# Ordering of the early layer-norm statistics in the Vector engine's tail of the last graph-attention layer

A Trainium2 kernel in raw Bass, reviewed for correctness before it was run.

## The reference

~~~python
import numpy as np
import jax
import jax.numpy as jnp
def _softmax(x, axis=-1):
    return jax.nn.softmax(x, axis=axis)
def _gelu(x):
    return jax.nn.gelu(x, approximate=True)
def _silu(x):
    return jax.nn.silu(x)
def _sigmoid(x):
    return jax.nn.sigmoid(x)
def _layernorm(x, axis=-1, eps=1e-05):
    m = jnp.mean(x, axis=axis, keepdims=True)
    v = jnp.var(x, axis=axis, keepdims=True)
    return (x - m) / jnp.sqrt(v + eps)
def _scatter_add(tgt, idx, src, axis=0):
    return tgt.at[idx].add(src)
def _segment_sum(src, seg, n):
    return jax.ops.segment_sum(src, seg, n)
kernel_name = 'mk_gnn_resnorm_d4_gnn_r8_0a070f'
def setup_inputs(seed: int=0):
    np.random.seed(seed)
    _w = jnp.asarray
    def _rec_inputs():
        import jax
        import jax.numpy as jnp
        _gk = jax.random.key(seed)
        x = -0.0002928 + 1 * jax.random.normal(jax.random.fold_in(_gk, 1), (1024, 512), jnp.float32)
        src = jax.random.randint(jax.random.fold_in(_gk, 2), (16384,), 0, 1024, jnp.int32)
        dst = jnp.minimum((1024 * jax.random.uniform(jax.random.fold_in(_gk, 3), (16384,)) ** 2.0).astype(jnp.int32), 8191)
        _o = jnp.argsort(dst, stable=True)
        src = src[_o]
        dst = dst[_o]
        return (x, src, dst)
    x, src, dst = _rec_inputs()
    def _L0_gnn_setup():
        import jax, jax.numpy as jnp
        import numpy as np
        N = 1024
        D = 512
        E = 32768
        STEPS = 3
        key = jax.random.key(seed)
        k1, k2, k3 = jax.random.split(key, 3)
        x = jax.random.normal(k1, (N, D), dtype=jnp.float32)
        edge_index = jax.random.randint(k2, (2, E), 0, N, dtype=jnp.int32)
        W = jax.random.normal(k3, (D, D), dtype=jnp.float32) / np.sqrt(D)
        b = jnp.zeros((D,), dtype=jnp.float32)
        diffusion_weights = jnp.ones((STEPS + 1,), dtype=jnp.float32) / (STEPS + 1)
        return {'x': x, 'edge_index': edge_index, 'W': W, 'b': b, 'diffusion_weights': diffusion_weights}
    _L0_gnn_all = _L0_gnn_setup()
    _L0_gnn_in = {k: v for k, v in _L0_gnn_all.items() if k in ('W', 'b', 'diffusion_weights')}
    del _L0_gnn_all
    def _L1_gnn_setup():
        import jax, jax.numpy as jnp
        import numpy as np
        N_SRC = 6250
        N_EDGES = 18750
        D_IN = 512
        D_OUT = 512
        key = jax.random.key(seed)
        k1, k2, k3, k4, k5 = jax.random.split(key, 5)
        src_h = jax.random.normal(k1, (N_SRC, D_IN), dtype=jnp.float32)
        W = jax.random.normal(k2, (D_OUT, D_IN), dtype=jnp.float32) * (1.0 / np.sqrt(D_IN))
        b = jax.random.normal(k3, (D_OUT,), dtype=jnp.float32) * 0.01
        src_idx = jax.random.randint(k4, (N_EDGES,), 0, N_SRC, dtype=jnp.int64) if jax.config.jax_enable_x64 else jax.random.randint(k4, (N_EDGES,), 0, N_SRC, dtype=jnp.int32)
        dst_idx = jax.random.randint(k5, (N_EDGES,), 0, N_SRC, dtype=src_idx.dtype)
        return {'src_h': src_h, 'W': W, 'b': b, 'src_idx': src_idx, 'dst_idx': dst_idx, 'n_dst': N_SRC}
    _L1_gnn_all = _L1_gnn_setup()
    _L1_gnn_in = {k: v for k, v in _L1_gnn_all.items() if k in ('W', 'b')}
    del _L1_gnn_all
    def _L2_gnn_setup():
        import jax, jax.numpy as jnp
        import numpy as np
        N = 6250
        IN_CH = 512
        OUT_CH = 512
        DEG = 32
        E = N * DEG
        key = jax.random.key(seed)
        kx, kwc, kwn, kb, ke = jax.random.split(key, 5)
        x = jax.random.normal(kx, (N, IN_CH), dtype=jnp.float32)
        bound = 1.0 / np.sqrt(IN_CH)
        wc = jax.random.uniform(kwc, (IN_CH, OUT_CH), minval=-bound, maxval=bound, dtype=jnp.float32)
        wn = jax.random.uniform(kwn, (IN_CH, OUT_CH), minval=-bound, maxval=bound, dtype=jnp.float32)
        bias = jax.random.uniform(kb, (OUT_CH,), minval=-bound, maxval=bound, dtype=jnp.float32)
        src = jnp.repeat(jnp.arange(N, dtype=jnp.int64), DEG)
        dst = jax.random.randint(ke, (E,), 0, N, dtype=jnp.int64)
        edge_index = jnp.stack([src, dst], axis=0)
        return {'x': x, 'wc': wc, 'wn': wn, 'bias': bias, 'edge_index': edge_index}
    _L2_gnn_all = _L2_gnn_setup()
    _L2_gnn_in = {k: v for k, v in _L2_gnn_all.items() if k in ('wc', 'wn', 'bias')}
    del _L2_gnn_all
    def _L3_gnn_setup():
        import jax, jax.numpy as jnp
        import numpy as np
        N, E, H, D_IN, D_PRIME = (6250, 100000, 8, 512, 64)
        def _segment_softmax(scores, seg, num_segments):
            smax = jax.ops.segment_max(scores, seg, num_segments=num_segments)
            ex = jnp.exp(scores - smax[seg])
            denom = jax.ops.segment_sum(ex, seg, num_segments=num_segments)
            return ex / denom[seg]
        key = jax.random.key(seed)
        ks = jax.random.split(key, 6)
        x = jax.random.normal(ks[0], (N, D_IN), dtype=jnp.float32)
        edge_index = jax.random.randint(ks[1], (2, E), 0, N)
        Ws = jax.random.normal(ks[2], (H, D_IN, D_PRIME), dtype=jnp.float32) * 0.05
        Wb = jax.random.normal(ks[3], (H, D_PRIME), dtype=jnp.float32) * 0.05
        a_w = jax.random.normal(ks[4], (H, 2 * D_PRIME), dtype=jnp.float32) * 0.05
        a_b = jax.random.normal(ks[5], (H,), dtype=jnp.float32) * 0.05
        return dict(x=x, edge_index=edge_index, Ws=Ws, Wb=Wb, a_w=a_w, a_b=a_b)
    _L3_gnn_all = _L3_gnn_setup()
    _L3_gnn_in = {k: v for k, v in _L3_gnn_all.items() if k in ('Ws', 'Wb', 'a_w', 'a_b')}
    del _L3_gnn_all
    return {'x': x, 'src': src, 'dst': dst, 'L0_gnn_W': _L0_gnn_in['W'], 'L0_gnn_b': _L0_gnn_in['b'], 'L0_gnn_diffusion_weights': _L0_gnn_in['diffusion_weights'], 'L1_gnn_W': _L1_gnn_in['W'], 'L1_gnn_b': _L1_gnn_in['b'], 'L2_gnn_wc': _L2_gnn_in['wc'], 'L2_gnn_wn': _L2_gnn_in['wn'], 'L2_gnn_bias': _L2_gnn_in['bias'], 'L3_gnn_Ws': _L3_gnn_in['Ws'], 'L3_gnn_Wb': _L3_gnn_in['Wb'], 'L3_gnn_a_w': _L3_gnn_in['a_w'], 'L3_gnn_a_b': _L3_gnn_in['a_b']}
def reference(x, src, dst, L0_gnn_W, L0_gnn_b, L0_gnn_diffusion_weights, L1_gnn_W, L1_gnn_b, L2_gnn_wc, L2_gnn_wn, L2_gnn_bias, L3_gnn_Ws, L3_gnn_Wb, L3_gnn_a_w, L3_gnn_a_b):
    import jax
    import jax.numpy as jnp
    def _L0_gnn_ref(x, edge_index, W, b, diffusion_weights):
        import jax, jax.numpy as jnp
        import numpy as np
        N = 1024
        D = 512
        E = 32768
        STEPS = 3
        h = x @ W + b
        row, col = (edge_index[0], edge_index[1])
        adj = jnp.zeros((N, N), dtype=h.dtype)
        adj = adj.at[row, col].set(1.0)
        adj = adj.at[col, row].set(1.0)
        adj = adj + jnp.eye(N, dtype=h.dtype)
        row_sum = adj.sum(axis=1, keepdims=True)
        adj = adj / jnp.maximum(row_sum, 1.0)
        out = diffusion_weights[0] * h
        cur = h
        for i in range(STEPS):
            cur = adj @ cur
            out = out + diffusion_weights[i + 1] * cur
        return jax.nn.relu(out)
    def _L1_gnn_ref(src_h, W, b, src_idx, dst_idx, n_dst):
        import jax, jax.numpy as jnp
        import numpy as np
        N_SRC = 6250
        N_EDGES = 18750
        D_IN = 512
        D_OUT = 512
        msgs = src_h[src_idx]
        agg = jax.ops.segment_sum(msgs, dst_idx, num_segments=n_dst)
        return agg @ W.T + b
    def _L2_gnn_ref(x, wc, wn, bias, edge_index):
        import jax, jax.numpy as jnp
        import numpy as np
        N = 6250
        IN_CH = 512
        OUT_CH = 512
        DEG = 32
        E = N * DEG
        alpha = x @ wc
        beta = x @ wn
        src, dst = (edge_index[0], edge_index[1])
        sums = jax.ops.segment_sum(beta[dst], src, num_segments=x.shape[0])
        counts = jax.ops.segment_sum(jnp.ones_like(src, dtype=beta.dtype), src, num_segments=x.shape[0])
        gamma = sums / counts[:, None]
        return alpha + gamma + bias
    def _L3_gnn_ref(x, edge_index, Ws, Wb, a_w, a_b):
        import jax, jax.numpy as jnp
        import numpy as np
        N, E, H, D_IN, D_PRIME = (6250, 100000, 8, 512, 64)
        def _segment_softmax(scores, seg, num_segments):
            smax = jax.ops.segment_max(scores, seg, num_segments=num_segments)
            ex = jnp.exp(scores - smax[seg])
            denom = jax.ops.segment_sum(ex, seg, num_segments=num_segments)
            return ex / denom[seg]
        v_src, v_tgt = (edge_index[0], edge_index[1])
        n = x.shape[0]
        outs = []
        for h in range(Ws.shape[0]):
            Wx = x @ Ws[h] + Wb[h]
            d = Wx.shape[-1]
            s = Wx[v_tgt] @ a_w[h, :d] + Wx[v_src] @ a_w[h, d:] + a_b[h]
            s = jax.nn.leaky_relu(s, negative_slope=0.2)
            alpha = _segment_softmax(s, v_tgt, n)
            outs.append(jax.ops.segment_sum(alpha[:, None] * Wx[v_src], v_tgt, num_segments=n))
        return jnp.stack(outs, axis=1).reshape(n, -1)
    edge_index = jnp.stack([src, dst])
    x = _layernorm(x + _L0_gnn_ref(x, edge_index, L0_gnn_W, L0_gnn_b, L0_gnn_diffusion_weights), axis=-1)
    x = _layernorm(x + _L1_gnn_ref(x, L1_gnn_W, L1_gnn_b, src, dst, 1024), axis=-1)
    x = _layernorm(x + _L2_gnn_ref(x, L2_gnn_wc, L2_gnn_wn, L2_gnn_bias, edge_index), axis=-1)
    x = _layernorm(x + _L3_gnn_ref(x, edge_index, L3_gnn_Ws, L3_gnn_Wb, L3_gnn_a_w, L3_gnn_a_b), axis=-1)
    return x
_drawn_inputs = setup_inputs
def setup_inputs(seed=0):
    import zlib
    import numpy as np
    out = dict(_drawn_inputs(seed))
    spreads = {'L0_gnn_b': (0.0, 0.1), 'L0_gnn_diffusion_weights': (0.25, 0.6)}
    factors = {'L1_gnn_b': 8.0, 'L3_gnn_a_b': 8.0}
    for name, (base, spread) in spreads.items():
        noise = np.random.default_rng([zlib.crc32(name.encode()), seed]).standard_normal(out[name].shape)
        drawn = base * np.exp(spread * noise) if base else spread * noise
        out[name] = jnp.asarray(drawn.astype(out[name].dtype))
    for name, factor in factors.items():
        out[name] = (out[name] * factor).astype(out[name].dtype)
    return out
~~~

## The kernel before

This version failed with a data race:

~~~text
RaceCondition: Single-core race (core 0)
READ(xcur) without proper synchronization with prior op WRITE(xcur) which is DVE instruction #530, but this READ is only synchronized with DVE instructions through #529.
Prior Instruction I-8752 : DVE TensorTensor wait:S[att_in]>=11 out=[dt.float32@xcur_set+320:[[4096, 128], [512, 8], [1, 64]]] in=[dt.float32@xcur_set+320:[[4096, 128], [512, 8], [1, 64]], dt.float32@c32_set+6793:[[8192, 128], [65, 8], [1, 64]]] op=AluOpType.add  update:S[att_in]++1
Current Instruction I-8753 : DVE BNStats out=[dt.float32@early_set:[[256, 128], [1, 6]]] in=[dt.float32@xcur_set:[[4096, 128], [1, 384]]]  update:S[st8_in]++1
~~~

Parts that the change does not touch are left out, as marked.

~~~python
from contextlib import ExitStack
import concourse.bass as bass
from concourse import mybir
from concourse.alu_op_type import AluOpType as ALU
F32 = mybir.dt.float32
F16 = mybir.dt.float16
BF16 = mybir.dt.bfloat16
I32 = mybir.dt.int32
ACT = mybir.ActivationFunctionType
AX = mybir.AxisListType.X
P = 128
N = 1024
D = 512
E = 16384
NT = N // P
KT = D // P
HALF = 512
H = 8
DH = D // H
STEPS = 3
EPS = 1e-5
SLOPE = 0.2
GROUP = 256
NG = E // GROUP
NC = GROUP // P
QC = 4
NQ = E // (QC * P)
WIN0 = 10
KEYS = NT * (NQ - 1 + WIN0)
RING = 3
WINDOW_BANKS = (0, 1, 6, 7)
WSCALE = 64.0
ASCALE = 1.0 / 32
EXACT = 2048.0
YW = 2 * (DH + 1)
OS = 9
VMAX, WXMAX = 3.5, 120.0
QMAX, QMIN = 8e6, 1e-30
LN16 = 2.772588722239781
CA = 2
HT = NT // 2 - 1
VCOL = 32
BSCALE = 64.0
BASE_IN, LO_IN, HI_IN, REL_IN, F_LO_IN, NEG_IN, PLACE_IN, BAD_IN, F_KEY_IN = range(3, 12)
BIG = 2.0 ** 40
HALVES = H // 4
CZ, AHEAD = 4, 4
DENSE_BANK = (6, 7, 0, 1, 2, 3, 4, 5, 6, 7, 0, 1, 6, 7, 0, 1)
DENSE_BEFORE = {8: 0, 9: 1, 10: 2, 11: 3, 12: 8, 13: 9, 14: 10, 15: 11}
EARLY = 4
LAST_BANKS = ((0, 3), (3, 6), (6, NT))
def window(q):
    return q + WIN0
def build(nc, x, xT, src, dst, W0, b0, dw, W1T, b1, wc, wn, b2, W3, W3T, b3, b3T, aw, ab, out):
    with ExitStack() as ctx:
        def sb(name, shape, dt):
            return ctx.enter_context(nc.sbuf_tensor(name, shape, dt))
        def sem(name):
            return ctx.enter_context(nc.semaphore(name))
        ps = ctx.enter_context(nc.psum_tensor("ps", [P, NT, HALF], F32))
# ... lines 61 to 70 left out
        WS = 4 * 2 * KT * D
# ... lines 72 to 80 left out
        SLOT = {"W0": 0, "W1": 1, "wc": 2, "wn": 3, "W3": 0}
# ... lines 82 to 90 left out
        OW = OS * (DH + 1)
# ... lines 92 to 164 left out
        u_rows = nc.dram_tensor("u_rows", (H, N), F32).ap()
# ... lines 166 to 180 left out
        T, EX, PR = (tep[:, 2 * i:2 * i + 2, :] for i in range(3))
# ... lines 182 to 187 left out
        S = Semaphores()
# ... lines 189 to 245 left out
        SMALL = 16 * 10
# ... lines 247 to 850 left out
        def _(dve):
# ... lines 852 to 936 left out
            with dve.If(flag(dve, 0)):
# ... lines 938 to 942 left out
                CHUNKS = NC * NG
# ... lines 944 to 1094 left out
            dve.memset(qc[:, :, NT:OS], 1.0).then_inc(S["qz"], 1)
            dve.wait_ge(S["wm_in"], NT)
            dve.wait_ge(S["nv_in"], NT + 2)
            dve.tensor_reduce(lim[:, 1:2], wm[:], AX, ALU.max).then_inc(S["lim_a"], 1)
            dve.tensor_reduce(lim[:, 2:3], vb[:].rearrange("p t h -> p (t h)"), AX, ALU.max, apply_absolute_value=True).then_inc(S["lim_a"], 1)
            dve.wait_ge(S["lim_a"], 2)
            ts(lim[:, 0:1], lim[:, 1:2], 1 / WXMAX, None, ALU.mult).then_inc(S["lim_a"], 1)
            dve.wait_ge(S["lim_a"], 3)
            stt(lim[:, 0:1], lim[:, 2:3], 1 / (VMAX * BIG), lim[:, 0:1], ALU.mult, ALU.max).then_inc(S["lim_a"], 1)
            dve.wait_ge(S["q_in"], 1)
            dve.wait_ge(S["qz"], 1)
            dve.wait_ge(S["lim_a"], 4)
            dve.tensor_reduce(lim[:, 1:2], qc[:].rearrange("p h t -> p (h t)"), AX, ALU.max).then_inc(S["lim_a"], 1)
            dve.tensor_reduce(lim[:, 3:4], qc[:].rearrange("p h t -> p (h t)"), AX, ALU.min).then_inc(S["lim_a"], 1)
            dve.wait_ge(S["lim_a"], 6)
            stt(lim[:, 0:1], lim[:, 1:2], 1 / QMAX, lim[:, 0:1], ALU.mult, ALU.max).then_inc(S["lim_a"], 1)
            ts(lim[:, 2:3], lim[:, 3:4], QMIN, None, ALU.is_lt).then_inc(S["lim_a"], 1)
            dve.wait_ge(S["lim_a"], 8)
            stt(lim[:, 0:1], lim[:, 2:3], 2.0, lim[:, 0:1], ALU.mult, ALU.max).then_inc(S["lim_in"], 1)
            dve.wait_ge(S["lim_done"], 1)
            link(dve.tensor_reduce(lim[0:1, 1:2], ps[0:1, 3, P:2 * P], AX, ALU.max))
            link(stt(lim[0:1, 2:3], f_flag[:, 1:2], 1 / EXACT, lim[0:1, 1:2], ALU.mult, ALU.max))
            ts(flags[:, 2:3], lim[0:1, 2:3], 1.0, None, ALU.is_gt).then_inc(S["mode"], 1)
            dve.wait_ge(S["mode"], 1)
            with dve.If(flag(dve, 2)):
                dve.wait_ge(S["y_lo"], NT + 2)
                dve.wait_ge(S["u_kept"], 16)
                dve.wait_ge(S["uv_done"], 1)
                ts(z0, uv[0:H], 1 / WSCALE, crow[:, 0:1], ALU.mult, ALU.add).then_inc(S["uv_in"], 1)
                dve.wait_ge(S["uv_in"], 1)
                glinks = [0]
                def glink(ins):
                    glinks[0] += 1
                    ins.then_inc(S["glink"], 1)
                    dve.wait_ge(S["glink"], glinks[0])
                glink(ts(vrow, uv[VCOL:VCOL + H], 1 / WSCALE, None, ALU.mult))
                glink(dve.tensor_reduce(crow[:, 1:2], vrow, AX, ALU.min))
                ts(wrow, vrow, crow[:, 1:2], 1.0, ALU.subtract, ALU.add).then_inc(S["w_row"], 1)
                dve.wait_ge(S["w_done"], 1)
                wcol = vc[:, 0, :]
                glink(dve.tensor_copy(wcol, ps[:, 0, 0:NT * H]))
                with dve.Fori(0, H) as h:
                    dve.wait_ge(S["most_free"], h + 1)
                    dve.memset(most, 0.0).then_inc(S["most_a"], 1)
                    for j in range(NT):
                        dve.wait_ge(S["most_a"], h * (2 * NT + 1) + (2 * j + 1))
                        ts(seen, c32[:, j, :], 1.0, wcol[:, bass.ds(j * H + h, 1)], ALU.min, ALU.mult).then_inc(S["most_a"], 1)
                        dve.wait_ge(S["most_a"], h * (2 * NT + 1) + (2 * j + 2))
                        tt(most, most, seen, ALU.max).then_inc(S["most_a"], 1)
                    dve.wait_ge(S["most_a"], h * (2 * NT + 1) + (2 * NT + 1))
                    dve.sem_inc(S["most_ready"], 1)
                    dve.wait_ge(S["most_done"], h + 1)
                    dve.tensor_reduce(mcol[:, :, bass.ds(h, 1)].rearrange("p t a -> p (t a)"),
                                      ps[:, 2:4, :].rearrange("p a (b n) -> p (a b) n", n=P), AX, ALU.max).then_inc(S["most_in"], 1)
                    dve.wait_ge(S["most_in"], h + 1)
                    dve.sem_inc(S["most_free"], 1)
                dve.wait_ge(S["m_done"], 1)
                glink(ts(mrow, ps[0:H, 0:2, :].rearrange("p a n -> p (a n)"), crow[:, 1:2], -1.0, ALU.add, ALU.add))
                glink(tt(zrow, z0, mrow, ALU.add))
                ins = stt(mrow, zrow, SLOPE, zrow, ALU.mult, ALU.max)
                ins.then_inc(S["m_in"], 1)
                dve.wait_ge(S["m_in"], 1)
                glink(tt(urow[:, 0, :], z0, mrow, ALU.subtract))
                glink(stt(urow[:, 1, :], z0, SLOPE, mrow, ALU.mult, ALU.subtract))
                glink(dve.tensor_copy(us[:, 0], urow))
                tt(us[:, 1], urow, us[:, 0], ALU.subtract).then_inc(S["us_lo"], 1)
                dve.wait_ge(S["v_done"], 1)
                for i, f in enumerate((1 - SLOPE, SLOPE)):
                    ts(vc[:, i, :], ps[:, 0, 0:NT * H], f, None, ALU.mult).then_inc(S["vc_ready"], 1)
                dve.wait_ge(S["us_lo"], 1)
                dve.wait_ge(S["vc_ready"], 2)
                def scores(h, q, j):
                    if j == 0:
                        dve.wait_ge(S["ub_ready"], h + 1)
                    dve.wait_ge(S["e_ready"], h * NT + (j + 1))
                    stt(T[:, j % 2, :], ub[:, q, 0, :], vc[:, 0, bass.ds(j * H + h, 1)], ub[:, q, 1, :],
                        ALU.add, ALU.max).then_inc(S["t_ready"], 1)
                def weights(h, j):
                    n = h * NT + j
                    dve.wait_ge(S["e_ready"], n + 3)
                    dve.wait_ge(S["p_free"], n + 1)
                    stt(PR[:, j % 2, :], EX[:, j % 2, :], 2.0, c32[:, j, :], ALU.min, ALU.mult).then_inc(S["p_ready"], 1)
                def head_out(h):
                    o = ps[:, 6:8, 0:4 * (DH + 1)].rearrange("p a (b d) -> p a b d", b=4)
                    dve.wait_ge(S["back_done"], h + 3)
                    ts(rden[:], o[:, :, :, DH], 1e-37, None, ALU.max).then_inc(S["rd_r"], 1)
                    dve.wait_ge(S["rd_r"], h * 2 + 1)
                    dve.reciprocal(rden[:], rden[:]).then_inc(S["rd_r"], 1)
                    dve.wait_ge(S["rd_r"], h * 2 + 2)
                    tt(att.rearrange("p (a b) d -> p a b d", a=2), o[:, :, :, 0:DH],
                       rden[:].unsqueeze(3).broadcast_to([P, 2, 4, DH]), ALU.mult).then_inc(S["back_free"], 1)
                    dve.wait_ge(S["back_free"], h + 2)
                    xs = xcur[:, :, bass.ds(h * DH, DH)]
                    tt(xs, xs, att, ALU.add).then_inc(S["att_added"], 1)
                scores(0, 0, 0)
                with dve.Fori(0, H // 2) as hp:
                    for q in range(2):
                        h = hp * 2 + q
                        for j in range(NT):
                            if j < NT - 1:
                                scores(h, q, j + 1)
                            else:
                                scores(h + 1, 1 - q, 0)
                            weights(h, j)
                        head_out(h)
                dve.wait_ge(S["att_added"], H)
                for t in range(NT):
                    dve.bn_stats(st8[:, t, 0:6], xcur[:, t, 0:D - DH]).then_inc(S["st8_in"], 1)
                for t in range(NT):
                    dve.bn_stats(st8[:, t, 6:12], xcur[:, t, D - DH:D]).then_inc(S["st8_in"], 1)
                dve.drain()
                for t in range(NT):
                    dve.bn_aggr(mv8[:, t, :], st8[:, t, 0:12]).then_inc(S["mv8_in"], 1)
                dve.wait_ge(S["std8"], 1)
                link(dve.reciprocal(rstd[:], std[:]))
                link(tt(rstd[:], rstd[:], nan[:], ALU.add))
                stt(nmr[:], mv8[:, :, 0], -1.0, rstd[:], ALU.mult, ALU.mult).then_inc(S["scale8"], 1)
                dve.wait_ge(S["scale8"], 1)
                for t in range(1, NT, 2):
                    ts(xcur[:, t, :], xcur[:, t, :], rstd[:, t:t + 1], nmr[:, t:t + 1], ALU.mult, ALU.add).then_inc(S["out_odd"], 1)
            with dve.Else():
                def mask(h, j):
                    n = h * NT + j
                    if j == 0 and h >= CZ:
                        dve.wait_ge(S["head_done"], h - CZ + 1)
                    dve.wait_ge(S["above_in"], n + 1)
                    tt(cz[h % CZ][:, j, :], above[:, n % AHEAD, :], cst[:, j, :], ALU.min).then_inc(S["cz_ready"], 1)
                def dense_evict(i):
                    dve.wait_ge(S["dense_done"], i + 1)
                    dve.tensor_copy(dense[:, i // 2, i % 2 * 4:i % 2 * 4 + 4, :].rearrange("p h d -> p (h d)"),
                                    ps[:, DENSE_BANK[i], 0:4 * (DH + 1)]).then_inc(S["dense_dve"], 1)
                def combine(h):
                    q = h % 2
                    o = ps[:, 2 + 3 * q:5 + 3 * q, 0:3 * YW].rearrange("p a (b d) -> p a b d", b=3)
                    c = comb[:, q].rearrange("p (a b) d -> p a b d", a=3)
                    qh = qc[:, h, :].rearrange("p (a b) -> p a b", a=3)
                    dve.wait_ge(S["head_done"], h + 1)
                    if h >= 2:
                        dve.wait_ge(S["att_in"], 2 * (h - 1))
                    tt(c, o[:, :, :, 0:DH + 1], qh.unsqueeze(3).broadcast_to([P, 3, 3, DH + 1]),
                       ALU.mult).then_inc(S["comb_ready"], 1)
                    dve.wait_ge(S["comb_ready"], 2 * h + 1)
                    tt(c, c, o[:, :, :, DH + 1:YW], ALU.subtract).then_inc(S["comb_ready"], 1)
                    dve.wait_ge(S["comb_ready"], 2 * h + 2)
                    full = comb[:, q, 0:NT, :]
                    tt(full, full, dense[:, :, h, :], ALU.add).then_inc(S["den_ready"], 1)
                    dve.wait_ge(S["den_ready"], 3 * h + 1)
                    ts(rdf[:, q, 0:NT], comb[:, q, 0:NT, DH], 1e-37, None, ALU.max).then_inc(S["den_ready"], 1)
                    dve.wait_ge(S["den_ready"], 3 * h + 2)
                    dve.reciprocal(rdf[:, q, 0:NT], rdf[:, q, 0:NT]).then_inc(S["den_ready"], 1)
                    dve.wait_ge(S["den_ready"], 3 * h + 3)
                    part = comb[:, q, 0:NT, 0:DH]
                    tt(part, part, rdf[:, q, 0:NT].unsqueeze(2).broadcast_to([P, NT, DH]), ALU.mult).then_inc(S["att_in"], 1)
                    dve.wait_ge(S["att_in"], 2 * h + 1)
                    xs = xcur[:, :, h * DH:(h + 1) * DH]
                    tt(xs, xs, part, ALU.add).then_inc(S["att_in"], 1)
                def last_part(b):
                    h, q = H - 1, (H - 1) % 2
                    t0, t1 = LAST_BANKS[b]
                    n = t1 - t0
                    o = ps[:, 2 + 3 * q + b, 0:n * YW].rearrange("p (t d) -> p t d", t=n)
                    c = comb[:, q, t0:t1, :]
                    dve.wait_ge(S["head_done"], H + b)
                    link(tt(c, o[:, :, 0:DH + 1], qc[:, h, t0:t1].unsqueeze(2).broadcast_to([P, n, DH + 1]), ALU.mult))
                    link(tt(c, c, o[:, :, DH + 1:YW], ALU.subtract))
                    link(tt(c, c, dense[:, t0:t1, h, :], ALU.add))
                    link(ts(rdf[:, q, t0:t1], c[:, :, DH], 1e-37, None, ALU.max))
                    link(dve.reciprocal(rdf[:, q, t0:t1], rdf[:, q, t0:t1]))
                    part = c[:, :, 0:DH]
                    link(tt(part, part, rdf[:, q, t0:t1].unsqueeze(2).broadcast_to([P, n, DH]), ALU.mult))
                    xs = xcur[:, t0:t1, h * DH:(h + 1) * DH]
                    link(tt(xs, xs, part, ALU.add))
                    for t in range(t0, t1):
                        dve.bn_stats(st8[:, t, 12:18], xcur[:, t, D - DH:D]).then_inc(S["st8_in"], 1)
                    dve.drain()
                    for t in range(t0, t1):
                        dve.bn_aggr(mv8[:, t, :], st8[:, t, :]).then_inc(S["mv8_in"], 1)
                def last_norm(b):
                    t0, t1 = LAST_BANKS[b]
                    dve.wait_ge(S["std8"], b + 1)
                    link(dve.reciprocal(rstd[:, t0:t1], std[:, t0:t1]))
                    link(tt(rstd[:, t0:t1], rstd[:, t0:t1], nan[:, t0:t1], ALU.add))
                    stt(nmr[:, t0:t1], mv8[:, t0:t1, 0], -1.0, rstd[:, t0:t1], ALU.mult, ALU.mult).then_inc(S["scale8"], 1)
                    dve.wait_ge(S["scale8"], b + 1)
                    for t in range(t0 + (t0 + 1) % 2, t1, 2):
                        ts(xcur[:, t, :], xcur[:, t, :], rstd[:, t:t + 1], nmr[:, t:t + 1], ALU.mult, ALU.add).then_inc(S["out_odd"], 1)
                dve.wait_ge(S["y_lo"], NT + 2)
                dve.wait_ge(S["uvc_done"], NT)
                evicted = 1
                for h in range(CZ):
                    for j in range(NT):
                        mask(h, j)
                        if (h * NT + j) % 3 == 2 and evicted < 2 * NT:
                            dense_evict(evicted)
                            evicted += 2
                for h in range(H - 2):
                    combine(h)
                    if h + CZ < H:
                        for j in range(NT):
                            mask(h + CZ, j)
                for t in range(NT):
                    dve.bn_stats(st8[:, t, 0:6], xcur[:, t, 0:D - 2 * DH]).then_inc(S["st8_in"], 1)
                combine(H - 2)
                dve.wait_ge(S["att_in"], 2 * (H - 1))
                for t in range(NT):
                    dve.bn_stats(st8[:, t, 6:12], xcur[:, t, D - 2 * DH:D - DH]).then_inc(S["st8_in"], 1)
                last_part(0)
                last_norm(0)
                last_part(1)
                last_part(2)
                last_norm(1)
                last_norm(2)
def kernel(**inputs):
    import numpy as np
    import concourse.bacc as bacc
    from concourse.bass_utils import run_bass_kernel_spmd
    g = {k: np.asarray(v) for k, v in inputs.items()}
    laid = {
        "x": g["x"], "xT": g["x"].T, "src": g["src"], "dst": g["dst"],
        "W0": g["L0_gnn_W"], "b0": g["L0_gnn_b"], "dw": g["L0_gnn_diffusion_weights"],
        "W1T": g["L1_gnn_W"].T, "b1": g["L1_gnn_b"],
        "wc": g["L2_gnn_wc"], "wn": g["L2_gnn_wn"], "b2": g["L2_gnn_bias"],
        "W3": g["L3_gnn_Ws"].transpose(1, 0, 2).reshape(D, D),
        "W3T": g["L3_gnn_Ws"].transpose(0, 2, 1).reshape(D, D),
        "b3": g["L3_gnn_Wb"].reshape(D), "b3T": g["L3_gnn_Wb"].reshape(KT, P).T, "aw": g["L3_gnn_a_w"], "ab": g["L3_gnn_a_b"],
    }
    laid = {k: np.ascontiguousarray(v) for k, v in laid.items()}
    nc = bacc.Bacc("TRN2", target_bir_lowering=False, num_devices=1)
    aps = {k: nc.dram_tensor(f"in_{k}", v.shape, mybir.dt.from_np(v.dtype), kind="ExternalInput").ap()
           for k, v in laid.items()}
    out = nc.dram_tensor("out", (N, D), F32, kind="ExternalOutput").ap()
    build(nc, **aps, out=out)
    r = run_bass_kernel_spmd(nc, [{f"in_{k}": v for k, v in laid.items()}], core_ids=[0])
    return r.results[0]["out"]
~~~

## The change

The last layer norm is overlapped with the attention heads. `bn_stats` over the columns of heads 0 to 5 runs before head 6 is combined, the columns of head 6 follow, and the last head is finished, aggregated and normalised bank by bank. The change adds a wait on `att_in` so that the first statistics pass starts only after head 5 has been added into `xcur`. The other branch keeps a simpler tail over all tiles.

~~~diff
--- before.py
+++ after.py
@@ -1291,8 +1291,9 @@
                     combine(h)
                     if h + CZ < H:
                         for j in range(NT):
                             mask(h + CZ, j)
+                dve.wait_ge(S["att_in"], 2 * (H - 2))
                 for t in range(NT):
                     dve.bn_stats(st8[:, t, 0:6], xcur[:, t, 0:D - 2 * DH]).then_inc(S["st8_in"], 1)
                 combine(H - 2)
                 dve.wait_ge(S["att_in"], 2 * (H - 1))
~~~

## The check

The check is the build for the chip, then a run in the instruction-level simulator with its race detector on. The run must end, and the outputs must be finite and agree with the reference within bounds. The ways it can end:

A. it passes
B. a data race: two accesses to the same memory (SBUF, PSUM or DRAM) that nothing orders, a PSUM bank conflict among them
C. a semaphore race: a wait that different increments can meet, or an increment or clear that is not ordered with a wait and can change what the wait sees
D. deadlock or hang: instructions wait on each other for ever, whether the build finds the cycle, the simulator stops, or the run times out
E. NaN or inf turns up in an output or on the way
F. wrong values: finite, but they differ from the reference by more than the check allows
G. a read of memory that was never written or still holds another tile's data, or an access out of bounds
H. the build refuses the kernel: no space, an operand or instruction that the hardware rules do not allow, or a check of the builder such as low-precision accumulation
I. the chip stops the program with an error

## The review, before the run

**The reported race.** `combine(h)` raises `att_in` twice, so `combine(5)` ends at 12. Its last instruction is `tt(xs, xs, part, ALU.add)`, which waits for 11 and is the writer in the report. The new `dve.wait_ge(S["att_in"], 2 * (H - 2))` waits for 12 and precedes every read of `xcur[:, t, 0:384]`. All 12 increments come from earlier instructions on the same queue, so the wait is exact and can be met. This race is closed.

**Checked and found safe.**
- `combine(6)` writes columns 384:448 and takes `att_in` to 14. The wait `2 * (H - 1)` = 14 stands before the statistics over those columns.
- `comb[:, 0]` in `combine(6)` was last read by `combine(4)`, which ended at 10. `comb[:, 1]` in `last_part` was last read by `combine(5)`, covered by 12.
- The three `st8` slices 0:6, 6:12 and 12:18 are disjoint. They cover 384 + 64 + 64 = 512 columns. The unequal segments need an aggregation that uses counts, which the 448/64 split in the other branch needs too.
- `dve.drain()` stands between the last `bn_stats` and `bn_aggr`. The PSUM page of the Trainium skill says drain waits until the engine is idle.
- `LAST_BANKS` covers tiles 0–2, 3–5 and 6–7 in banks 5, 6 and 7. The waits on `head_done` are 8, 9 and 10. They need three increments from PE for the last head, in code not shown.
- Odd tiles in `last_norm` are 1, then 3 and 5, then 7. That makes four increments of `out_odd`, as in the other branch.
- `mv8` reaches the `nmr` step through `std8`, provided ScalarE waits on `mv8_in`. That code is not shown.
- `dense_evict` takes i = 1, 3, …, 15. The 32 masks give ten openings for eight evictions. `combine(4)` and `combine(5)` already read the odd halves that `last_part` reads.

**Least trusted: `link` across the two branches.** Its definition is not shown. Its sibling is: `glinks[0] += 1`, `ins.then_inc(S["glink"], 1)`, `dve.wait_ge(S["glink"], glinks[0])`. That is a count kept at build time. A separate `glink` inside the `If` makes sense if `link` works the same way and must not advance in a branch that may not run. Every other wait shown is also a monotone count.

Yet the tail of the `If` body calls `link` twice:
- `link(dve.reciprocal(rstd[:], std[:]))`
- `link(tt(rstd[:], rstd[:], nan[:], ALU.add))`

Python traces both bodies, `If` first. Say the count is L before the branch. The `If` tail takes it to L+2, and nothing shown between the `If` and the `Else` winds it back.

The earlier report shows `att_in` at 11, so the run takes the `Else`. There the semaphore still stands at L. The first `link` in `last_part(0)` raises it to L+1 and then waits for L+3. The only instructions shown that could supply the difference are behind that wait or in the untaken branch.

DVE then stops for good. `mv8_in` and `scale8` never rise, so ScalarE and the output stores would starve. The old race fired before any `link` in this branch, so it would have hidden the hang.

This suspicion closes only if `link` resets or decrements its semaphore, and no shown line does that. If it does, the visible tail is consistent and the version should pass.

**Other risks.** `st8` lives in `early_set`, whose other users are not shown. ScalarE's waits on `mv8_in` in groups of 3, 3 and 2 are not shown either. Either could hold a further race. Numerics look unchanged.

Chances: A 0.34, B 0.08, C 0.01, D 0.52, E 0.01, F 0.02, G 0.01, H 0.01, I 0.00.

Forecast: D

## The result

The version deadlocked.

~~~text
DeadlockException: Deadlock detected!
simulate(): machine quiescent with 21 timeline(s) still parked — deadlock:
  core 0 I-1541: parked on SemWait { wait: SyncWait { sync_type: semaphore, id: 179, ant_name: Some("mv8_in"), wait_mode: sem_ge_imm, wait_value: Some(3), wait_reg: None }, receive_overhead_ns: 8 }
  core 0 I-1543: parked on DeviceAcquire { device: Engine { engine: Activation, component: WAIT_STAGE }, role: OTHER, parts: DeviceParts { mask: 65535, mode: 0 } }
  core 0 I-1544: parked on DeviceAcquire { device: Engine { engine: Activation, component: WAIT_STAGE }, role: OTHER, parts: DeviceParts { mask: 65535, mode: 0 } }
  core 0 I-1546: parked on DeviceAcquire { device: Engine { engine: Activation, component: WAIT_STAGE }, role: OTHER, parts: DeviceParts { mask: 65535, mode: 0 } }
  core 0 I-1548: parked on DeviceAcquire { device: Engine { engine: Activation, component: WAIT_STAGE }, role: OTHER, parts: DeviceParts { mask: 65535, mode: 0 } }
  core 0 I-1550: parked on DeviceAcquire { device: Engine { engine: Activation, component: WAIT_STAGE }, role: OTHER, parts: DeviceParts { mask: 65535, mode: 0 } }
  core 0 I-1552: parked on DeviceAcquire { device: Engine { engine: Activation, component: WAIT_STAGE }, role: OTHER, parts: DeviceParts { mask: 65535, mode: 0 } }
  core 0 I-1553: parked on DeviceAcquire { device: Engine { engine: Activation, component: WAIT_STAGE }, role: OTHER, parts: DeviceParts { mask: 65535, mode: 0 } }
  core 0 I-8789: parked on SemWait { wait: SyncWait { sync_type: semaphore, id: 230, ant_name: Some("link"), wait_mode: sem_ge_imm, wait_value: Some(17), wait_reg: None }, receive_overhead_ns: 7 }
  core 0 I-8791: parked on DeviceAcquire { device: Engine { engine: DVE, component: WAIT_STAGE }, role: OTHER, parts: DeviceParts { mask: 65535, mode: 0 } }
  core 0 I-8793: parked on DeviceAcquire { device: Engine { engine: DVE, component: WAIT_STAGE }, role: OTHER, parts: DeviceParts { mask: 65535, mode: 0 } }
  core 0 I-8795: parked on DeviceAcquire { device: Engine { engine: DVE, component: WAIT_STAGE }, role: OTHER, parts: DeviceParts { mask: 65535, mode: 0 } }
  core 0 I-8797: parked on DeviceAcquire { device: Engine { engine: DVE, component: WAIT_STAGE }, role: OTHER, parts: DeviceParts { mask: 65535, mode: 0 } }
  core 0 I-8799: parked on DeviceAcquire { device: Engine { engine: DVE, component: WAIT_STAGE }, role: OTHER, parts: DeviceParts { mask: 65535, mode: 0 } }
[cut]
~~~

## The repair

A later version passed the same check. Against the failing version:

~~~diff
--- before.py
+++ after.py
@@ -1109,18 +1109,19 @@
             dve.wait_ge(S["lim_a"], 6)
             stt(lim[:, 0:1], lim[:, 1:2], 1 / QMAX, lim[:, 0:1], ALU.mult, ALU.max).then_inc(S["lim_a"], 1)
             ts(lim[:, 2:3], lim[:, 3:4], QMIN, None, ALU.is_lt).then_inc(S["lim_a"], 1)
             dve.wait_ge(S["lim_a"], 8)
             stt(lim[:, 0:1], lim[:, 2:3], 2.0, lim[:, 0:1], ALU.mult, ALU.max).then_inc(S["lim_in"], 1)
             dve.wait_ge(S["lim_done"], 1)
             link(dve.tensor_reduce(lim[0:1, 1:2], ps[0:1, 3, P:2 * P], AX, ALU.max))
             link(stt(lim[0:1, 2:3], f_flag[:, 1:2], 1 / EXACT, lim[0:1, 1:2], ALU.mult, ALU.max))
             ts(flags[:, 2:3], lim[0:1, 2:3], 1.0, None, ALU.is_gt).then_inc(S["mode"], 1)
+            before_branch = links[0]
             dve.wait_ge(S["mode"], 1)
             with dve.If(flag(dve, 2)):
                 dve.wait_ge(S["y_lo"], NT + 2)
                 dve.wait_ge(S["u_kept"], 16)
                 dve.wait_ge(S["uv_done"], 1)
                 ts(z0, uv[0:H], 1 / WSCALE, crow[:, 0:1], ALU.mult, ALU.add).then_inc(S["uv_in"], 1)
                 dve.wait_ge(S["uv_in"], 1)
                 glinks = [0]
                 def glink(ins):
@@ -1207,18 +1208,19 @@
                     dve.bn_aggr(mv8[:, t, :], st8[:, t, 0:12]).then_inc(S["mv8_in"], 1)
                 dve.wait_ge(S["std8"], 1)
                 link(dve.reciprocal(rstd[:], std[:]))
                 link(tt(rstd[:], rstd[:], nan[:], ALU.add))
                 stt(nmr[:], mv8[:, :, 0], -1.0, rstd[:], ALU.mult, ALU.mult).then_inc(S["scale8"], 1)
                 dve.wait_ge(S["scale8"], 1)
                 for t in range(1, NT, 2):
                     ts(xcur[:, t, :], xcur[:, t, :], rstd[:, t:t + 1], nmr[:, t:t + 1], ALU.mult, ALU.add).then_inc(S["out_odd"], 1)
             with dve.Else():
+                links[0] = before_branch
                 def mask(h, j):
                     n = h * NT + j
                     if j == 0 and h >= CZ:
                         dve.wait_ge(S["head_done"], h - CZ + 1)
                     dve.wait_ge(S["above_in"], n + 1)
                     tt(cz[h % CZ][:, j, :], above[:, n % AHEAD, :], cst[:, j, :], ALU.min).then_inc(S["cz_ready"], 1)
                 def dense_evict(i):
                     dve.wait_ge(S["dense_done"], i + 1)
                     dve.tensor_copy(dense[:, i // 2, i % 2 * 4:i % 2 * 4 + 4, :].rearrange("p h d -> p (h d)"),
~~~

## Which parts matter

Each of these was run through the same check:

- only the part of the repair at lines 1118 to 1118 (from `dve.wait_ge(S["mode"], 1)`) of the failing version: deadlocked, as before

## Why

The fault is a count that Python keeps while the kernel is being built. It runs on across two branches of which the chip executes only one.

The definition of `link` is not printed. The sibling `glink` is: it adds one to a list element, gives the instruction an increment and emits a wait for the new count. The repair saves and restores `links[0]`, which shows that `link` keeps the same kind of count.

Python traces both bodies in order. Call the count L where the `If` begins. Near the end of the `If` body stand `link(dve.reciprocal(rstd[:], std[:]))` and `link(tt(rstd[:], rstd[:], nan[:], ALU.add))`. They take the Python count to L+2. The `Else` body is traced next and starts from L+2.

At run time the `Else` is taken, so those two increments never happen and the semaphore enters the `Else` at L. No `link` runs there before `last_part(0)`. Its first link, the multiply with `qc`, raises the semaphore to L+1, but the wait emitted after it asks for L+3. The tool parks I-8789 on `link` with `wait_value: Some(17)`. If that is this first wait, L is 14 and the semaphore stands at 15. The message does not print the semaphore's value, so 14 and 15 are inferred.

In DVE order the wait for 17 comes first, and the next link increments of `last_part(0)` come after it. The other missing increments are in the untaken branch. In the code shown, DVE therefore waits for something that it alone supplies, later. I-8791 and the DVE entries below it are parked on DVE's wait stage behind it.

Later still in the same function stand the `bn_aggr` calls that raise `mv8_in`. I-1541 is parked on `mv8_in` at 3, which is the number of tiles in the first entry of `LAST_BANKS`. It waits for DVE, and the Activation entries after it are parked on that engine's wait stage. It is a consequence: DVE is parked on `link`, and no line shown has Activation raise that semaphore.

The wait added in this version did not cause the hang. The `link` calls are outside the change. The previous version stopped at I-8753, in the first statistics pass, before any `link` of the `Else` was reached. With the race gone, the run went far enough to meet the older fault. The repair leaves the new wait in place.

The repair has two lines. `before_branch = links[0]` records L after the last link in front of the branch. `links[0] = before_branch` opens the `Else` with that value again. The first wait then asks for L+1, which its own increment supplies, and each later link follows in step. The `If` body still counts from L, so its two `link` waits are in step as well. This is a cure, since each branch now counts only the increments that can have run.

The run with only the line before `dve.wait_ge(S["mode"], 1)` deadlocked as before. That line only stores a number and emits no instruction, so the restoring line is the effective one. It needs the saved value to name; the restoring line alone was not run.

The evidence does not settle what the `If` branch does when taken. No run is shown to take it.

## On a chip

A chip would hang too whenever it takes the `Else`, because the wait asks for increments that stand behind it on the same queue or in a branch not executed. The code gives this, and the hangs page of the Trainium skill ("Debugging Trainium Hangs") lists unsatisfiable semaphore waits as a cause of kernel hangs. On the `If` path these two links would agree with their counts, so this fault depends on the flag.

## The review in hindsight

The review forecast D and was right, for the right cause. The deciding step was to treat `link` as a count kept at build time, inferred from the printed `glink`, and then follow Python through both bodies: "The `If` tail takes it to L+2, and nothing shown between the `If` and the `Else` winds it back."

It also used the earlier race report to tell which branch runs, and saw that the old failure came before any `link` in that branch. Its prediction of a wait for L+3 fits the 17 in the message if L is 14. Its remark that `mv8_in` would never rise fits the parked wait for 3.

It said that the suspicion would close only if `link` reset or decremented its semaphore. The repair does neither: it winds the Python count back at the `Else`, the step that the review had noted as missing.

## What to carry to other kernels

When a helper counts increments in Python and emits waits from that count, check every runtime branch that calls it. The count must enter each branch with the value the semaphore really has there, so save it before the `If` and restore it at the `Else`. If the helper is also called after the branch, check that both paths leave the semaphore at the count in force there: a count that is too high hangs, and one that is too low lets waits pass early. When a change removes an early failure, trace the code after the old stopping point as if it were new, since the failing run did not reach it.
